# A change to a kernel

A Trainium2 kernel in raw Bass. Each change is traced through the code before it is run; then its result is given, and at the end why.

## The inputs

From the reference program:

~~~python
kernel_name = 'mk_xattn_ffn_d1_seqx_r8_e438d3'
~~~

The reference program's inputs, by name, type and shape:

~~~text
x: float32 [64, 64, 128]
ctx_1024: float32 [64, 64, 128]
mask_BxS2_ff1: float32 [64, 64]
L0_xattn_Wq: float32 [128, 128]
L0_xattn_bq: float32 [128]
L0_xattn_Wk: float32 [128, 128]
L0_xattn_bk: float32 [128]
L0_xattn_Wv: float32 [128, 128]
L0_xattn_bv: float32 [128]
L0_xattn_Wo: float32 [128, 128]
L0_xattn_bo: float32 [128]
L0_ffn_gate_w: float32 [128, 8]
L0_ffn_c_fc: float32 [8, 128, 512]
L0_ffn_fc_bias: float32 [8, 1, 512]
L0_ffn_c_proj: float32 [8, 512, 128]
L0_ffn_proj_bias: float32 [8, 1, 128]
~~~

## The kernel

This version passes the check below. Parts that the changes do not touch are left out, as marked.

~~~python
from contextlib import ExitStack
import concourse.bass as bass
import numpy as np
from concourse import mybir
F32 = mybir.dt.float32
F32R = mybir.dt.float32r
BF16 = mybir.dt.bfloat16
I32 = mybir.dt.int32
U32 = mybir.dt.uint32
ALU = mybir.AluOpType
ACT = mybir.ActivationFunctionType
AX = mybir.AxisListType
P = 128
TG = 4
NOWHERE = 1.0e6
EPS = 1e-5
def wait_before(engine, sem, value, met):
    if not isinstance(value, int):
        value = engine.compute_val(value)
    engine.wait_ge(met, 1)
    engine.wait_ge(sem, value)
def wait_later(engine, sem, value):
    if not isinstance(value, int) or value > 0:
        engine.wait_ge(sem, value)
class Chain:
    def __init__(self, engine, sem, per, turn):
        self.engine, self.sem, self.per, self.base, self.k = engine, sem, per, turn * per, 0
    def step(self, instruction):
        self.k += 1
        instruction.then_inc(self.sem, 1)
        self.engine.wait_ge(self.sem, self.base + self.k)
    def mark(self, instruction):
        self.k += 1
        instruction.then_inc(self.sem, 1)
    def end(self):
        assert self.k == self.per, (self.k, self.per)
def xattn_moe(nc, x, ctx_in, mask, wq, bq, wk, bk, wv, bv, wo, bo, gate_w, c_fc, fc_bias, c_proj, proj_bias, out):
    B, S, D = x.shape
    E, _, HID = c_fc.shape
    N = B * S
    H, DH = 16, D // 16
    PAIRS = H // 2
    GROUPS = N // (TG * P)
    TILES = N // P
    BG = TG * P // S
    TOK = TG * P
    CAP = int(1.25 * N * 2 / E)
    J = CAP // P
    HC = HID // P
    LINE = 2 * N
    ROW = D + 3
    SCALE = float(np.float32(1.0) / np.sqrt(np.float32(DH)))
    LOOPS = (GROUPS - 2) // 2
# ... lines 54 to 57 left out
    lines = nc.dram_tensor("lines", [E * LINE, ROW], F32, kind="Internal").ap()
    lines_fill = lines.rearrange("(e l) r -> e l r", e=E)[:, N:N + CAP, :].rearrange("e (p j) r -> p e (j r)", p=P)
    out_rows = out.rearrange("b s d -> (b s) d")
    with ExitStack() as stack:
        def sb(name, shape, dt=F32):
            return stack.enter_context(nc.sbuf_tensor(name, shape, dt))
        def sem(name):
            return stack.enter_context(nc.semaphore(name))
        bank = [stack.enter_context(nc.psum_tensor(f"bank{i}", [P, 512], F32)) for i in range(8)]
        score_bank, pt_bank, r_bank, o_bank, misc_a, misc_b = bank[0:2], bank[2], bank[3], bank[4:6], bank[6], bank[7]
# ... lines 68 to 70 left out
        before = sb("before", [P, P], BF16)
# ... lines 72 to 102 left out
        xT = sb("xT", [P, TOK])
        cT = sb("cT", [P, TOK])
# ... lines 105 to 110 left out
        total = sb("total", [P, 4, PAIRS])
        recip = sb("recip", [P, 4, PAIRS])
        half_rows = sb("half_rows", [P, 2, DH])
        recip_rows = [sb(f"recip_rows{i}", [P, PAIRS, 2, DH]) for i in range(2)]
        pT = [sb(f"pT{i}", [P, 512]) for i in range(2)]
        rT = sb("rT", [P, 512])
        o_mul = sb("o_mul", [P, 4, 2, S])
        oT = [sb(f"oT{i}", [P, TOK]) for i in range(2)]
        row = [sb(f"row{i}", [P, TG, ROW]) for i in range(2)]
        rows_at = [sb(f"rows_at{i}", [P, TG, 2], I32) for i in range(2)]
        stats2 = sb("stats2", [P, TG, 6])
        aggr2 = sb("aggr2", [P, TG, 2])
        rstd2 = sb("rstd2", [P, 4, TG])
        x2T = sb("x2T", [P, TOK])
        logits = sb("logits", [P, TG, E])
# ... lines 126 to 130 left out
        place = sb("place", [P, TG, 2, E])
# ... lines 132 to 147 left out
        fill = xs[0]
        names = """w_loaded small_loaded x_loaded0 x_loaded ctx_loaded0 ctx_loaded1 k_placed0 k_placed1 mask_placed stats_done ones_made
            consts_made fill_made filled setup v_bias_done out_bias_done heads_made inverted ln1_step rstd1_half rstd1_done rstd2_half centred
            xn_done xT_done cT_done k_done q_done v_done attn_done x2T_done logits_done ranks_done bias_done ffn_loaded keys_cleared0 keys_cleared1 values_cleared
            xT_copied cT_copied k_copied q_copied v_copied x2T_copied biased
            scores_done top_done shifted exp_done sum_step recip_done probsT_done probsT_copied
            heads_done recipT_copied o_step res_done ln2_step rstd2_done row_done
            route_step chosen_done gap_exp place_step scattered0 scattered1
            window_step start_done xs_loaded0 xs_loaded1 fc_loaded0 fc_loaded1 pj_loaded0 pj_loaded1
            xsT_done xsT_step xsT_split fc_step fc_split up_done gelu_done down_done slot_step y_done y_step y_scattered0 y_scattered1
            stored""".split()
        s = {n: sem(n) for n in names}
        x_loaded0, ln1_step = s["x_loaded0"], s["ln1_step"]
        ctx_loaded, k_placed = [s["ctx_loaded0"], s["ctx_loaded1"]], [s["k_placed0"], s["k_placed1"]]
        scattered, xs_loaded = [s["scattered0"], s["scattered1"]], [s["xs_loaded0"], s["xs_loaded1"]]
        fc_loaded, pj_loaded = [s["fc_loaded0"], s["fc_loaded1"]], [s["pj_loaded0"], s["pj_loaded1"]]
        y_scattered = [s["y_scattered0"], s["y_scattered1"]]
        AHEAD = 2
        LN1_STEPS, LN2_STEPS, ROUTE_STEPS, PLACE_STEPS, WINDOW_STEPS, SLOT_STEPS = 7, 8, 11, 7, 6, 6
        MIDDLE = dict(logits=0, choose=1, exp_gap=2, cT=0, xT=1, k=1, q=2, join1=2, attn=3, v=4, residual=5, ranks=5,
                      place=6, join0=6, normalise2=6, x2T=7)
        LAST = dict(logits=0, choose=1, exp_gap=2, ranks=1, place=2, join1=1, attn=2, residual=4, normalise2=5, x2T=5,
                    join0=6, logits1=6, choose1=7, ranks1=7)
        def groups(engine, body):
            body(0, 0, 0, True, False)
            body(1, 0, 1, False, False)
            with engine.Fori(1, GROUPS // 2 - 1) as i:
                body(2 * i, i, 0, False, False)
                body(2 * i + 1, i, 1, False, False)
            body(GROUPS - 2, GROUPS // 2 - 1, 0, False, False)
            body(GROUPS - 1, GROUPS // 2 - 1, 1, False, True)
        def experts(engine, body):
            body(0, 0, 0, False)
            body(1, 0, 1, False)
            with engine.Fori(1, E // 2 - 1) as i:
                body(2 * i, i, 0, False)
                body(2 * i + 1, i, 1, False)
            body(E - 2, E // 2 - 1, 0, False)
            body(E - 1, E // 2 - 1, 1, True)
        block = stack.enter_context(nc.Block())
        @block.sync
        def _(sp):
            def load_ctx(g, par):
                sp.dma_start(ctx_s[par][:, :, :], ctx_v[:, bass.ds(g * TG, TG), :]).then_inc(ctx_loaded[par], 16)
            def store_residual(g):
                wait_before(sp, s["res_done"], g + 1, s["consts_made"])
                sp.dma_start(out_v[:, bass.ds(g * TG, TG), :], res[:, bass.ds(g * TG, TG), :]).then_inc(s["stored"], 16)
            def place_keys(g, par):
                wait_before(sp, s["k_copied"], g + 1, s["consts_made"])
                for pair in range(PAIRS):
                    r = slice(2 * DH * pair, 2 * DH * (pair + 1))
                    sp.dma_start(k_blk[par][r, pair, :], kT[r, :]).then_inc(k_placed[par], 16)
# ... lines 200 to 205 left out
            sp.dma_start(fc_b[:, :], fc_bias).then_inc(s["ffn_loaded"], 16)
            sp.dma_start(pj_b[:, :, :], proj_bias.rearrange("e a d -> a e d").to_broadcast([P, E, D])).then_inc(s["ffn_loaded"], 16)
            sp.wait_ge(s["setup"], 4)
            sp.wait_ge(s["consts_made"], 1)
# ... lines 210 to 212 left out
            place_keys(0, 0)
            def body(g, half, par, first, last):
                if not (last or first):
                    wait_before(sp, s["cT_done"], g, s["consts_made"])
                    load_ctx(g + 1, 1 - par)
                if not last:
                    if not first:
                        wait_before(sp, s["scores_done"], BG * g, s["consts_made"])
                    place_keys(g + 1, 1 - par)
                if not first:
                    store_residual(g - 1)
            groups(sp, body)
            store_residual(GROUPS - 1)
            def load_weights(e, par):
                sp.dma_start(fc_s[par][:, :], c_fc.rearrange("e d h -> d e h")[:, bass.ds(e, 1), :].rearrange("d e h -> d (e h)")
                             ).then_inc(fc_loaded[par], 16)
                sp.dma_start(pj_s[par][:, :, :], c_proj.rearrange("e (c p) d -> p e c d", p=P)[:, bass.ds(e, 1), :, :]
                             .rearrange("p e c d -> p (e c) d")).then_inc(pj_loaded[par], 16)
            def window_start(e):
                return sp.value_load(start_i[0:1, bass.ds(e, 1)], min_val=0, max_val=E * LINE - CAP)
            def load_window(par, start):
                sp.dma_start(xs[par][:, :, :].rearrange("p j r -> p (j r)"),
                             lines[bass.ds(start, CAP), :].rearrange("(p j) r -> p (j r)", p=P)).then_inc(xs_loaded[par], 16)
# ... lines 236 to 253 left out
        def _(pool):
# ... lines 255 to 265 left out
            def rstd(variance, half, out_, n, gate, done):
                pool.tensor_tensor(half, variance, eps_t[:, 0:n], ALU.add).then_inc(s["rstd1_half"], 1)
                pool.wait_ge(s["rstd1_half"], gate)
                pool.tensor_tensor(out_, half, half_t[:, 0:n], ALU.pow).then_inc(done, 1)
            def normalise1(g, par, loop=True):
                wait_later(pool, s["xT_done"], g - 1)
                x_g = res[:, bass.ds(g * TG, TG), :]
                m, q = (a[:, bass.ds(g * TG, TG)].rearrange("p (t b) -> p t b", b=1).to_broadcast([P, TG, D]) for a in (mean1, rstd1))
                pool.tensor_tensor(xn[par][:, :, :], x_g, m, ALU.subtract).then_inc(s["centred"], 1)
                pool.wait_ge(s["centred"], g)
                pool.tensor_tensor(xn[par][:, :, :], xn[par][:, :, :], q, ALU.mult).then_inc(s["xn_done"], 1)
            def bias_residual(g, read=False):
                if not read:
                    wait_before(pool, s["centred"], g, s["consts_made"])
                r = res[:, bass.ds(g * TG, TG), :]
                pool.tensor_tensor(r, r, out_bias[:, :].rearrange("p (a d) -> p a d", a=1).to_broadcast([P, TG, D]), ALU.add).then_inc(s["biased"], 1)
            pool.wait_ge(ln1_step, LN1_STEPS)
            rstd(ln[:, 1, 0:TG], ln[:, 2, 0:TG], ln[:, 3, 0:TG], TG, 1, s["rstd1_done"])
# ... lines 284 to 302 left out
            for e in range(E):
                pool.dma_start(lines_fill[:, e, :], fill[:, :, :].rearrange("p j r -> p (j r)")).then_inc(s["filled"], 16)
            def route(g, half, par, tiles=range(TG)):
                wait_before(pool, s["place_step"], PLACE_STEPS * (g + 1), s["consts_made"])
                for t in tiles:
                    for k in range(2):
                        pool.indirect_dma_start(
                            lines, bass.IndirectOffsetOnAxis(ap=rows_at[par][:, t, k:k + 1], axis=0), row[par][:, t, :], None,
                            bounds_check=E * LINE - 1, oob_is_err=False).then_inc(scattered[par], 16)
            def power2(g):
                pool.wait_ge(s["ln2_step"], LN2_STEPS * (g + 1))
                wait_later(pool, s["row_done"], g)
                pool.tensor_tensor(rstd2[:, 2, :], aggr2[:, :, 0], minus_t[:, :], ALU.mult)
                rstd(aggr2[:, :, 1], rstd2[:, 0, :], rstd2[:, 1, :], TG, g + 3, s["rstd2_half"])
                pool.wait_ge(s["rstd2_half"], g + 1)
                pool.tensor_tensor(rstd2[:, 3, :], rstd2[:, 1, :], rstd2[:, 2, :], ALU.mult).then_inc(s["rstd2_done"], 1)
            pool.wait_ge(s["out_bias_done"], 2)
            pool.wait_ge(s["xn_done"], 1)
            bias_residual(0, True)
            bias_residual(1)
            def body(g, half, par, first, last):
                if not (isinstance(g, int) and g + 2 >= GROUPS):
                    normalise1(g + 2, par)
                    bias_residual(g + 2)
                if isinstance(g, int) and g == 1:
                    pool.wait_ge(s["filled"], 16 * E)
                if last:
                    route(g - 2, half - 1, par)
                if not first:
                    power2(g - 1)
                if not (last or isinstance(g, int) and g < 2):
                    route(g - 2, half - 1, par)
            groups(pool, body)
            route(GROUPS - 2, 0, 0, range(0, TG // 2))
            power2(GROUPS - 1)
            route(GROUPS - 2, 0, 0, range(TG // 2, TG))
            route(GROUPS - 1, 0, 1)
            def scatter(e, half, par, last):
                pool.wait_ge(s["slot_step"], SLOT_STEPS * (e + 1))
                wait_later(pool, y_scattered[1 - par], 16 * J * (half + par))
                for j in range(J):
                    if j % 4 == 0:
                        wait_before(pool, s["y_done"], 3 * e + j // 4 + 1, s["consts_made"])
                    pool.indirect_dma_start(
                        out_rows, bass.IndirectOffsetOnAxis(ap=y_at[par][:, j:j + 1], axis=0), y_s[par][:, j, :], None,
                        bounds_check=N - 1, oob_is_err=False, compute_op=ALU.add).then_inc(y_scattered[par], 16)
            pool.wait_ge(s["stored"], 16 * GROUPS)
            experts(pool, scatter)
            for par in range(2):
                pool.wait_ge(y_scattered[par], 16 * J * E // 2)
        @block.scalar
        def _(act):
            for i, b_ in enumerate((bq, bk, bv)):
                act.dma_start(cols[:, i:i + 1], b_.rearrange("(p a) -> p a", a=1)).then_inc(s["small_loaded"], 16)
            act.dma_start(mask_in[:, :], mask).then_inc(s["small_loaded"], 16)
            act.dma_start(bo_b[:, :], bo.rearrange("(a d) -> a d", a=1).to_broadcast([P, D])).then_inc(s["small_loaded"], 16)
            act.dma_start(gate_s[:, :], gate_w).then_inc(s["small_loaded"], 16)
            def copy(dst, src, done, **bias):
                act.activation(dst, src, ACT.Identity, **bias).then_inc(done, 1)
            def copy_cT(g):
                act.wait_ge(s["cT_done"], g + 1)
                wait_later(act, s["v_done"], g)
                copy(cT[:, :], misc_a[:, :], s["cT_copied"])
            def copy_xT(g):
                act.wait_ge(s["xT_done"], g + 1)
                wait_later(act, s["q_done"], g)
                copy(xT[:, :], misc_b[:, :], s["xT_copied"])
            def copy_k(g, half, par):
                act.wait_ge(s["k_done"], g + 1)
                wait_later(act, k_placed[1 - par], 16 * PAIRS * (half if par == 0 else half + 1))
                copy(kT[:, :], misc_a[:, :], s["k_copied"], bias=cols[:, 1:2])
            def copy_q(g, par):
                act.wait_ge(s["q_done"], g + 1)
                for h2 in range(2):
                    copy(q_blk[par][:, :, h2, :], misc_a[:, :].rearrange("p (b q) -> p b q", b=BG), s["q_copied"],
                         bias=q_bias[:, h2:h2 + 1], scale=q_scale[:, h2:h2 + 1])
            def copy_v(g, par):
                act.wait_ge(s["v_done"], g + 1)
                for pp in range(2):
                    r = slice(S * pp, S * (pp + 1))
                    copy(v_blk[par][r, :, :, pp, :].rearrange("k b j c -> k (b j) c"),
                         misc_a[r, :].rearrange("k (a c) -> k a c", c=2 * DH), s["v_copied"])
            def exp(n, k):
                act.wait_ge(s["shifted"], n + 1)
                act.activation(probs[k % 4][:, :, :], probs[k % 4][:, :, :], ACT.Exp).then_inc(s["exp_done"], 1)
            def copy_probsT(n, b, first):
                act.wait_ge(s["probsT_done"], n + 1)
                if not (first and b < 2):
                    act.wait_ge(s["heads_done"], n - 1)
                copy(pT[b % 2][:, :], pt_bank[:, :], s["probsT_copied"])
            def copy_recipT(quad, first):
                act.wait_ge(s["heads_done"], 4 * (quad + 1))
                if not first:
                    act.wait_ge(s["o_step"], 2 * quad)
                copy(rT[:, :], r_bank[:, :], s["recipT_copied"])
            def copy_x2T(g):
                act.wait_ge(s["x2T_done"], g + 1)
                wait_later(act, s["logits_done"], g)
                copy(x2T[:, :], misc_a[:, :], s["x2T_copied"])
            def normalise2(g, half, par):
                act.wait_ge(s["rstd2_done"], g + 1)
                wait_later(act, scattered[par], 16 * 2 * TG * half)
                for t in range(TG):
                    last = act.activation(row[par][:, t, 0:D], res[:, bass.ds(g * TG + t, 1), :].rearrange("p a d -> p (a d)"),
                                          ACT.Identity, bias=rstd2[:, 3, t:t + 1], scale=rstd2[:, 1, t:t + 1])
                last.then_inc(s["row_done"], 1)
            def exp_gap(g):
                act.wait_ge(s["chosen_done"], g + 1)
                act.activation(gap[:, 1, :], gap[:, 0, :], ACT.Exp).then_inc(s["gap_exp"], 1)
# ... lines 412 to 419 left out
            for n in range(AHEAD):
                exp(n, n)
            def body(g, half, par, first, last):
                for b in range(BG):
                    n = BG * g + b
                    at = LAST if last else MIDDLE
                    copy_probsT(n, b, first)
                    if b == 1 and not first:
                        copy_recipT(2 * g - 1, False)
                    if b == 5:
                        copy_recipT(2 * g, first)
                    if b == at["exp_gap"] and not (isinstance(g, int) and g < 2):
                        exp_gap(g - 2)
                    if not (last and b >= BG - AHEAD):
                        exp(n + AHEAD, b + AHEAD)
                    if not last:
                        if b == at["cT"]:
                            copy_cT(g + 1)
                        if b == at["xT"]:
                            copy_xT(g + 1)
                        if b == at["k"]:
                            copy_k(g + 1, half if par == 0 else half + 1, 1 - par)
                        if b == at["q"]:
                            copy_q(g + 1, 1 - par)
                        if b == at["v"]:
                            copy_v(g + 1, 1 - par)
                    if not first:
                        if b == at["normalise2"]:
                            normalise2(g - 1, half if par == 1 else half - 1, 1 - par)
                        if b == at["x2T"]:
                            copy_x2T(g - 1)
# ... lines 451 to 457 left out
            def gelus(e, half, par, last):
                act.wait_ge(s["bias_done"], e + 1)
                for c in range(HC):
                    for i, (a, b) in enumerate(((0, 512), (512, 1024), (1024, CAP))):
                        act.wait_ge(s["up_done"], 3 * HC * e + 3 * c + i + 1)
                        act.activation(hT[:, c, a:b], bank[(3 * c + i) % 4][:, 0:b - a], ACT.Gelu,
                                       bias=fc_e[par][:, c:c + 1]).then_inc(s["gelu_done"], 1)
            experts(act, gelus)
        @block.vector
        def _(dve):
            v = nc.vector
            v.memset(mask_rows[:, :, :], 0.0).then_inc(s["setup"], 1)
            def ln1(t0, t1, turn):
                ch = Chain(dve, ln1_step, LN1_STEPS, turn)
                m, var, tmp = ln[:, 0, t0:t1], ln[:, 1, t0:t1], ln[:, 2, t0:t1]
                st = stats[:, t0:t1, :]
                ch.step(v.tensor_tensor(m, st[:, :, 1], st[:, :, 4], ALU.add))
                ch.step(v.tensor_scalar(m, m, 0.5, None, ALU.mult))
                ch.step(v.tensor_tensor(tmp, st[:, :, 1], m, ALU.subtract))
                ch.step(v.tensor_tensor(tmp, tmp, tmp, ALU.mult))
                ch.step(v.tensor_tensor(var, st[:, :, 2], st[:, :, 5], ALU.add))
                ch.step(v.tensor_scalar(var, var, 1.0 / D, None, ALU.mult))
                ch.step(v.tensor_tensor(var, var, tmp, ALU.add))
                ch.end()
# ... lines 482 to 494 left out
            dve.wait_ge(s["out_bias_done"], 1)
            v.tensor_scalar(q_scale[:, :], q_scale[:, :], SCALE, None, ALU.mult).then_inc(s["setup"], 1)
            dve.wait_ge(s["setup"], 2)
            dve.wait_ge(s["small_loaded"], 16 * 6)
            v.tensor_scalar(q_bias[:, :], q_scale[:, :], cols[:, 0:1], None, ALU.mult).then_inc(s["setup"], 1)
            mch = Chain(dve, s["window_step"], 6, 0)
            mch.step(v.tensor_scalar(mask_f[:, 0, :], mask_in[:, :], -1.0, 1.0, ALU.mult, ALU.add))
# ... lines 502 to 509 left out
            v.memset(three_ones[0:3, :], 1.0).then_inc(s["ones_made"], 1)
            v.memset(half_rows[:, :, :], 0.0).then_inc(s["heads_made"], 1)
            dve.wait_ge(s["heads_made"], 1)
            for h2 in range(2):
                v.memset(half_rows[S * h2:S * (h2 + 1), h2, :], 1.0).then_inc(s["heads_made"], 1)
            dve.wait_ge(s["heads_made"], 3)
            dve.wait_ge(s["x_loaded"], 16)
# ... lines 517 to 520 left out
            dve.wait_ge(s["attn_done"], 1)
            v.tensor_tensor(out_bias[:, :], misc_b[:, 0:D], bo_b[:, :], ALU.add).then_inc(s["out_bias_done"], 1)
            def top_of(n, k):
                dve.wait_ge(s["scores_done"], n + 1)
                sc = score_bank[k % 2][:, :].rearrange("p (a k) -> p a k", k=S)
                v.reduce_max(top[:, k % 4, :], sc, AX.X).then_inc(s["top_done"], 1)
            def shift(n, k):
                sc = score_bank[k % 2][:, :].rearrange("p (a k) -> p a k", k=S)
                wait_later(dve, s["probsT_done"], n - 3)
                dve.wait_ge(s["top_done"], n + 1)
                v.tensor_tensor(probs[k % 4][:, :, :], sc,
                                top[:, k % 4, :].rearrange("p (a b) -> p a b", b=1).to_broadcast([P, PAIRS, S]),
                                ALU.subtract).then_inc(s["shifted"], 1)
            def sums(n, k):
                dve.wait_ge(s["exp_done"], n + 1)
                v.reduce_sum(total[:, k % 4, :], probs[k % 4][:, :, :], AX.X).then_inc(s["sum_step"], 1)
            def invert(n, k):
                dve.wait_ge(s["sum_step"], n + 1)
                v.reciprocal(recip[:, k % 4, :], total[:, k % 4, :]).then_inc(s["inverted"], 1)
            def spread(n, k):
                wait_later(dve, s["heads_done"], n - 1)
                dve.wait_ge(s["inverted"], n + 1)
                v.tensor_tensor(recip_rows[k % 2][:, :, :, :].rearrange("p a h c -> p a (h c)"),
                                recip[:, k % 4, :].rearrange("p (a b) -> p a b", b=1).to_broadcast([P, PAIRS, 2 * DH]),
                                half_rows[:, :, :].rearrange("p (b h) c -> p b (h c)", b=1).to_broadcast([P, PAIRS, 2 * DH]),
                                ALU.mult).then_inc(s["recip_done"], 1)
            def join_heads(quad, par, q2):
                dve.wait_ge(s["recipT_copied"], quad + 1)
                v.tensor_tensor(o_mul[:, :, :, :].rearrange("p b h q -> p (b h q)"), o_bank[q2][:, :], rT[:, :], ALU.mult).then_inc(s["o_step"], 1)
                dve.wait_ge(s["o_step"], 2 * quad + 1)
                v.tensor_tensor(oT[par][:, q2 * 256:(q2 + 1) * 256].rearrange("p (b q) -> p b q", b=4),
                                o_mul[:, :, 0, :], o_mul[:, :, 1, :], ALU.add).then_inc(s["o_step"], 1)
            def residual(g):
                dve.wait_ge(s["attn_done"], g + 2)
                dve.wait_ge(s["biased"], g + 1)
                r = res[:, bass.ds(g * TG, TG), :]
                v.tensor_tensor(r, misc_b[:, :].rearrange("p (t d) -> p t d", t=TG), r, ALU.add).then_inc(s["res_done"], 1)
                wait_before(dve, s["res_done"], g + 1, s["setup"])
                ch = Chain(dve, s["ln2_step"], LN2_STEPS, g)
                for t in range(TG):
                    ch.mark(v.bn_stats(stats2[:, t, :], res[:, bass.ds(g * TG + t, 1), :].rearrange("p a d -> p (a d)")))
                wait_before(dve, s["ln2_step"], ch.base + TG, s["setup"])
                for t in range(TG):
                    ch.mark(v.bn_aggr(aggr2[:, t, :], stats2[:, t, :]))
                ch.end()
            def choose(g):
                dve.wait_ge(s["logits_done"], g + 1)
                ch = Chain(dve, s["route_step"], ROUTE_STEPS, g)
                ch.mark(v.tensor_copy(logits[:, :, :].rearrange("p t e -> p (t e)"), misc_b[:, 0:TG * E]))
                wait_before(dve, s["route_step"], ch.base + 1, s["setup"])
                for t in range(TG):
                    ch.mark(v.max(best[:, t, :], logits[:, t, :]))
                wait_before(dve, s["route_step"], ch.base + 1 + TG, s["setup"])
                for t in range(TG):
                    ch.mark(v.max_index(best_at[:, t, :], best[:, t, :], logits[:, t, :]))
                dve.wait_ge(s["route_step"], ch.base + 1 + 2 * TG)
                wait_later(dve, s["ranks_done"], g)
                ch.step(v.tensor_tensor(chosen[:, :, :, :],
                                        best_at[:, :, 0:2].rearrange("p t (k a) -> p t k a", a=1).to_broadcast([P, TG, 2, E]),
                                        iota8[:, :].rearrange("p (a b e) -> p a b e", a=1, b=1).to_broadcast([P, TG, 2, E]), ALU.is_equal))
                v.tensor_tensor(gap[:, 0, :], best[:, :, 1], best[:, :, 0], ALU.subtract).then_inc(s["chosen_done"], 1)
                ch.mark(v.tensor_tensor(signed[:, :, :, :].rearrange("p t k e -> p t (k e)"), chosen[:, :, :, :].rearrange("p t k e -> p t (k e)"),
                                        sign[:, :, :].rearrange("p k e -> p (k e)").rearrange("p (a c) -> p a c", a=1).to_broadcast([P, TG, 2 * E]), ALU.mult))
                ch.end()
            def place_rows(g, half, par):
                dve.wait_ge(s["ranks_done"], g + 1)
                ch = Chain(dve, s["place_step"], PLACE_STEPS, g)
                nr = next_row[:, :, :].rearrange("p k e -> p (k e)")
                ch.step(v.tensor_tensor(place[:, :, :, :].rearrange("p t k e -> p t (k e)"),
                                        misc_b[:, 0:TG * 2 * E].rearrange("p (t c) -> p t c", t=TG),
                                        nr.rearrange("p (a c) -> p a c", a=1).to_broadcast([P, TG, 2 * E]), ALU.add))
                ch.step(v.tensor_tensor(place[:, :, :, :], place[:, :, :, :], chosen[:, :, :, :], ALU.mult))
                ch.step(v.reduce_sum(place_f[:, :, :], place[:, :, :, :], AX.X))
                v.tensor_copy(rows_at[par][:, :, :], place_f[:, :, :])
                ch.mark(v.tensor_tensor(nr, misc_b[:, TG * 2 * E:(TG + 1) * 2 * E], nr, ALU.add))
                dve.wait_ge(s["gap_exp"], g + 1)
                ch.step(v.tensor_scalar(gap[:, 2, :], gap[:, 1, :], 1.0, None, ALU.add))
                ch.step(v.reciprocal(row[par][:, :, D], gap[:, 2, :]))
                v.tensor_copy(row[par][:, :, D + 2], number[:, bass.ds(g * TG, TG)])
                ch.mark(v.tensor_tensor(row[par][:, :, D + 1], row[par][:, :, D], gap[:, 1, :], ALU.mult))
                ch.end()
# ... lines 602 to 604 left out
            def body(g, half, par, first, last):
                for b in range(BG):
                    n = BG * g + b
                    at = LAST if last else MIDDLE
                    more = not (last and b >= BG - AHEAD)
                    late = not (isinstance(g, int) and g < 2)
                    if more:
                        top_of(n + AHEAD, b + AHEAD)
                    if not (first and b == 0):
                        spread(n - 1, b + BG - 1)
                    if b == at["residual"] and not first:
                        residual(g - 1)
                    sums(n, b)
                    if more:
                        shift(n + AHEAD, b + AHEAD)
                    invert(n, b)
                    if b == at["choose"] and late:
                        choose(g - 2)
                    if b == at["place"] and late:
                        place_rows(g - 2, half - 1, par)
                    if b == at["join1"] and not first:
                        join_heads(2 * g - 1, 1 - par, 1)
                    if b == at["join0"]:
                        join_heads(2 * g, par, 0)
                    if last and b == at["choose1"]:
                        choose(g - 1)
            groups(dve, body)
            spread(BG * GROUPS - 1, BG - 1)
            place_rows(GROUPS - 2, 0, 0)
            join_heads(2 * GROUPS - 1, 1, 1)
            residual(GROUPS - 1)
            choose(GROUPS - 1)
            place_rows(GROUPS - 1, 0, 1)
            wch = Chain(dve, s["window_step"], WINDOW_STEPS, 1)
            wch.step(v.tensor_scalar(first_f[:, :], middle[:, :], -float(CAP), None, ALU.add))
            wch.step(v.tensor_scalar(n_all[:, :], next_row[:, 0, :], 1.0, None, ALU.add))
# ... lines 641 to 646 left out
            def split_weights(e, half, par):
                high, low = (part[:, :] for part in fc_r[par])
                dve.wait_ge(fc_loaded[par], 16 * (half + 1))
                v.tensor_copy(high, fc_s[par][:, :]).then_inc(s["fc_step"], 1)
                v.tensor_copy(fc_e[par][:, :], fc_b[:, bass.ds(e * HC, HC)]).then_inc(s["bias_done"], 1)
                dve.wait_ge(s["fc_step"], e + 1)
                v.tensor_tensor(low, fc_s[par][:, :], high, ALU.subtract).then_inc(s["fc_split"], 1)
            def split_tokens(e, par, i):
                a, b = 512 * i, min(512 * (i + 1), CAP)
                high, low = (part[:, a:b] for part in xsT[par])
                dve.wait_ge(s["xsT_done"], 3 * e + i + 1)
                wait_later(dve, s["up_done"], 3 * HC * (e - 1))
                v.tensor_copy(high, bank[4 + i % 2][:, 0:b - a]).then_inc(s["xsT_step"], 1)
                dve.wait_ge(s["xsT_step"], 3 * e + i + 1)
                v.tensor_tensor(low, bank[4 + i % 2][:, 0:b - a], high, ALU.subtract).then_inc(s["xsT_split"], 1)
            def weigh(e, par, i):
                j0, j1 = 4 * i, min(4 * i + 4, J)
                n = j1 - j0
                dve.wait_ge(s["down_done"], J * e + j1)
                v.tensor_tensor(y_s[par][:, j0:j1, :], bank[6 + i % 2][:, 0:n * D].rearrange("p (j d) -> p j d", j=n),
                                pj_b[:, bass.ds(e, 1), :].to_broadcast([P, n, D]), ALU.add).then_inc(s["y_step"], 1)
                dve.wait_ge(s["y_step"], 3 * e + i + 1)
                v.tensor_tensor(y_s[par][:, j0:j1, :], y_s[par][:, j0:j1, :],
                                slot_w[par][:, j0:j1].rearrange("p (j a) -> p j a", a=1).to_broadcast([P, n, D]), ALU.mult).then_inc(s["y_done"], 1)
            def weigh_slots(e, half, par):
                wait_later(dve, y_scattered[par], 16 * J * half)
# ... lines 673 to 684 left out
            def expert(e, half, par, last):
                weigh_slots(e, half, par)
                if not last:
                    nh = half if par == 0 else half + 1
                    split_weights(e + 1, nh, 1 - par)
                    split_tokens(e + 1, 1 - par, 0)
                    split_tokens(e + 1, 1 - par, 1)
                weigh(e, par, 0)
                if not last:
                    split_tokens(e + 1, 1 - par, 2)
                weigh(e, par, 1)
                weigh(e, par, 2)
# ... lines 697 to 702 left out
        def _(pe):
            mm = nc.tensor.matmul
            def transposed(dst, src, done):
                for t in range(TG):
                    last = nc.tensor.transpose(dst[:, t * P:(t + 1) * P], src[:, t, 0:D], ident[:, :])
                last.then_inc(done, 1)
            def task_cT(g, par, ctx_count):
                pe.wait_ge(ctx_loaded[par], 16 * ctx_count)
                transposed(misc_a, ctx_s[par], s["cT_done"])
            def task_xT(g, par):
                pe.wait_ge(s["xn_done"], g + 1)
                transposed(misc_b, xn[par], s["xT_done"])
            def task_k(g):
                pe.wait_ge(s["cT_copied"], g + 1)
                mm(misc_a[:, :], wk_s, cT[:, :], start=True, stop=True).then_inc(s["k_done"], 1)
            def task_q(g):
                pe.wait_ge(s["xT_copied"], g + 1)
                pe.wait_ge(s["k_copied"], g + 1)
                mm(misc_a[:, :], wq_s, xT[:, :], start=True, stop=True).then_inc(s["q_done"], 1)
            def task_v(g):
                pe.wait_ge(s["q_copied"], 2 * (g + 1))
                w = wv_s.rearrange("p (j a c) -> p j a c", a=2, c=2 * DH)
                for b in range(BG):
                    for pp in range(2):
                        last = mm(misc_a[S * pp:S * (pp + 1), b * S:(b + 1) * S].rearrange("k (j c) -> k j c", j=TG),
                                  cT[:, b * S:(b + 1) * S], w[:, :, pp, :], start=True, stop=True)
                last.then_inc(s["v_done"], 1)
            def task_attn(g, par):
                pe.wait_ge(s["o_step"], 4 * (g + 1))
                for t in range(TG):
                    last = mm(misc_b[:, t * D:(t + 1) * D], oT[par][:, t * P:(t + 1) * P], wo_s, start=True, stop=True)
                last.then_inc(s["attn_done"], 1)
            def task_x2T(g, par):
                pe.wait_ge(s["row_done"], g + 1)
                transposed(misc_a, row[par], s["x2T_done"])
            def task_logits(g):
                pe.wait_ge(s["x2T_copied"], g + 1)
                pe.wait_ge(s["res_done"], g + 1)
                for t in range(TG):
                    for h in range(2):
                        last = mm(misc_b[S * h:S * (h + 1), t * E:(t + 1) * E], x2T[:, t * P + S * h:t * P + S * (h + 1)], gate_s[:, :],
                                  start=True, stop=True)
                last.then_inc(s["logits_done"], 1)
            def task_ranks(g):
                pe.wait_ge(s["route_step"], ROUTE_STEPS * (g + 1))
                c = 2 * E
                sg = signed[:, :, :, :].rearrange("p t k e -> p (t k e)")
                mm(misc_b[:, 0:TG * c], before[:, :], sg, start=True, stop=False, skip_group_check=True)
                for d in range(1, TG):
                    mm(misc_b[:, d * c:TG * c], all_ones[:, :], sg[:, 0:(TG - d) * c], start=False, stop=False, skip_group_check=True)
                for t in range(TG):
                    last = mm(misc_b[:, TG * c:(TG + 1) * c], all_ones[:, :], sg[:, t * c:(t + 1) * c],
                              start=False, stop=t == TG - 1, skip_group_check=True)
                last.then_inc(s["ranks_done"], 1)
            def scores(n, b, par):
                wait_later(pe, s["shifted"], n - 1)
                m = mask_rows[:, bass.ds(n, 1), :].to_broadcast([P, PAIRS, S])
                bank_ = score_bank[b % 2][:, :].rearrange("p (a k) -> p a k", k=S)
                mm(bank_, three_ones[:, :], m, start=True, stop=False)
                mm(bank_, q_blk[par][:, b, :, :].rearrange("p h q -> p (h q)"), k_blk[par][:, :, b * S:(b + 1) * S],
                   start=False, stop=True).then_inc(s["scores_done"], 1)
            def group_placed(half, par):
                pe.wait_ge(s["q_copied"], 2 * (2 * half + par + 1))
                pe.wait_ge(k_placed[par], 16 * PAIRS * (half + 1))
            def transpose_probs(n, b, first):
                pe.wait_ge(s["exp_done"], n + 1)
                if not (first and b == 0):
                    pe.wait_ge(s["probsT_copied"], n)
                for j in range(4):
                    last = nc.tensor.transpose(pt_bank[:, j * P:(j + 1) * P],
                                               probs[b % 4][:, 2 * j:2 * j + 2, :].rearrange("p a k -> p (a k)"), ident[:, :])
                last.then_inc(s["probsT_done"], 1)
            def heads(n, b, par, quad):
                pe.wait_ge(s["probsT_copied"], n + 1)
                q, into = b % 4, o_bank[b // 4]
                if q == 0:
                    wait_later(pe, s["o_step"], 2 * (quad - 1))
                    wait_later(pe, s["recipT_copied"], quad)
                for j in range(4):
                    mm(into[32 * j:32 * (j + 1), q * P:(q + 1) * P], v_blk[par][:, b, j, :, :].rearrange("k a c -> k (a c)"),
                       pT[b % 2][:, j * P:(j + 1) * P], start=True, stop=True)
                pe.wait_ge(s["recip_done"], n + 1)
                nc.tensor.transpose(r_bank[:, q * P:(q + 1) * P], recip_rows[b % 2][:, :, :, :].rearrange("p a h c -> p (a h c)"),
                                    ident[:, :]).then_inc(s["heads_done"], 1)
            pe.wait_ge(s["consts_made"], 5)
            task_xT(0, 0)
# ... lines 789 to 793 left out
            pe.wait_ge(s["small_loaded"], 16 * 6)
            mm(misc_b[:, 0:D], cols[:, 2:3].to_broadcast([P, P]), wo_s, start=True, stop=True).then_inc(s["attn_done"], 1)
            pe.wait_ge(s["v_copied"], 2)
            pe.wait_ge(s["ones_made"], 2)
# ... lines 798 to 801 left out
            def body(g, half, par, first, last):
                nh, np_ = (half, 1) if par == 0 else (half + 1, 0)
                for b in range(BG):
                    n = BG * g + b
                    if b < BG - AHEAD - 1:
                        scores(n + AHEAD + 1, b + AHEAD + 1, par)
                    elif not last:
                        if b == BG - AHEAD - 1:
                            group_placed(nh, np_)
                        scores(n + AHEAD + 1, b + AHEAD + 1 - BG, np_)
                    transpose_probs(n, b, first)
                    if b == 0:
                        if not first:
                            heads(n - 1, BG - 1, 1 - par, None)
                    else:
                        heads(n - 1, b - 1, par, 2 * g + (b - 1) // 4)
                    at = LAST if last else MIDDLE
                    late = not (isinstance(g, int) and g < 2)
                    if b == at["logits"] and late:
                        wait_later(pe, s["place_step"], PLACE_STEPS * (g - 2))
                        task_logits(g - 2)
                    if not last:
                        if b == at["cT"]:
                            wait_later(pe, s["x2T_copied"], g - 1)
                            task_cT(g + 1, 1 - par, nh + 1)
                        if b == at["xT"]:
                            if first:
                                pe.wait_ge(s["out_bias_done"], 2)
                            wait_later(pe, s["route_step"], ROUTE_STEPS * (g - 1))
                            task_xT(g + 1, 1 - par)
                        if b == at["k"]:
                            task_k(g + 1)
                        if b == at["q"]:
                            task_q(g + 1)
                        if b == at["v"]:
                            task_v(g + 1)
                    if last and b == at["ranks"]:
                        task_ranks(g - 2)
                    if b == at["attn"] and not first:
                        if last:
                            pe.wait_ge(s["place_step"], PLACE_STEPS * (g - 1))
                        else:
                            pe.wait_ge(s["xT_copied"], g + 2)
                        task_attn(g - 1, 1 - par)
                    if not last and b == at["ranks"] and late:
                        pe.wait_ge(s["res_done"], g)
                        task_ranks(g - 2)
                    if b == at["x2T"] and not first:
                        pe.wait_ge(s["v_copied"], 2 * (g + 1) if last else 2 * (g + 2))
                        task_x2T(g - 1, 1 - par)
                    if last and b == at["logits1"]:
                        task_logits(g - 1)
                    if last and b == at["ranks1"]:
                        task_ranks(g - 1)
            groups(pe, body)
            heads(BG * GROUPS - 1, BG - 1, 1, None)
            g = GROUPS - 1
            pe.wait_ge(s["place_step"], PLACE_STEPS * g)
            task_attn(g, 1)
            task_x2T(g, 1)
            pe.wait_ge(s["res_done"], g + 1)
            task_logits(g)
            task_ranks(g)
            def slots_T(e, half, par, i):
                pe.wait_ge(xs_loaded[par], 16 * (half + 1))
                wait_later(pe, s["xsT_split"], 3 * e + (1 if i == 2 else 0))
                for j in range(4 * i, min(4 * i + 4, J)):
                    last = nc.tensor.transpose(bank[4 + i % 2][:, (j - 4 * i) * P:(j - 4 * i + 1) * P], xs[par][:, j, 0:D], ident[:, :])
                last.then_inc(s["xsT_done"], 1)
# ... lines 871 to 894 left out
            def expert(e, half, par, last):
                nh = half if par == 0 else half + 1
                up(e, par)
                if not last:
                    slots_T(e + 1, nh, 1 - par, 0)
                    slots_T(e + 1, nh, 1 - par, 1)
                pe.wait_ge(pj_loaded[par], 16 * (half + 1))
                down(e, par, range(0, 4))
                if not last:
                    slots_T(e + 1, nh, 1 - par, 2)
                down(e, par, range(4, J))
# ... lines 906 to 908 left out
_INS = ["x", "ctx_1024", "mask_BxS2_ff1", "L0_xattn_Wq", "L0_xattn_bq", "L0_xattn_Wk", "L0_xattn_bk", "L0_xattn_Wv",
        "L0_xattn_bv", "L0_xattn_Wo", "L0_xattn_bo", "L0_ffn_gate_w", "L0_ffn_c_fc", "L0_ffn_fc_bias",
        "L0_ffn_c_proj", "L0_ffn_proj_bias"]
def kernel(**inputs):
# ... lines 913 to 916 left out
    for name in _INS:
# ... lines 918 to 922 left out
        args.append(nc.dram_tensor(f"in_{name}", a.shape, mybir.dt.from_np(a.dtype), kind="ExternalInput").ap())
    shape = inputs["x"].shape
    args.append(nc.dram_tensor("out_x", shape, F32, kind="ExternalOutput").ap())
# ... lines 926 to 929 left out
~~~

## The check

Each version is built for the chip and then run in the instruction-level simulator with its race detector on. The run must end, and the outputs must be finite and agree with the reference within bounds. A version can fail by a data race, a semaphore race, a deadlock, NaN or inf, wrong values, a read of memory that it has not written, or a refusal by the build. The simulator fills memory that was never written with NaN and refuses most reads of bytes that still belong to an earlier tile.

## Change 1, to the kernel above

~~~diff
--- before.py
+++ after.py
@@ -114,7 +114,7 @@
         recip_rows = [sb(f"recip_rows{i}", [P, PAIRS, 2, DH]) for i in range(2)]
         pT = [sb(f"pT{i}", [P, 512]) for i in range(2)]
         rT = sb("rT", [P, 512])
-        o_mul = sb("o_mul", [P, 4, 2, S])
+        o_mul = [sb(f"o_mul{i}", [P, 4, 2, S]) for i in range(2)]
         oT = [sb(f"oT{i}", [P, TOK]) for i in range(2)]
         row = [sb(f"row{i}", [P, TG, ROW]) for i in range(2)]
         rows_at = [sb(f"rows_at{i}", [P, TG, 2], I32) for i in range(2)]
@@ -151,7 +151,7 @@
             xn_done xT_done cT_done k_done q_done v_done attn_done x2T_done logits_done ranks_done bias_done ffn_loaded keys_cleared0 keys_cleared1 values_cleared
             xT_copied cT_copied k_copied q_copied v_copied x2T_copied biased
             scores_done top_done shifted exp_done sum_step recip_done probsT_done probsT_copied
-            heads_done recipT_copied o_step res_done ln2_step rstd2_done row_done
+            heads_done recipT_copied o_scaled o_joined res_done ln2_step rstd2_done row_done
             route_step chosen_done gap_exp place_step scattered0 scattered1
             window_step start_done xs_loaded0 xs_loaded1 fc_loaded0 fc_loaded1 pj_loaded0 pj_loaded1
             xsT_done xsT_step xsT_split fc_step fc_split up_done gelu_done down_done slot_step y_done y_step y_scattered0 y_scattered1
@@ -164,8 +164,8 @@
         y_scattered = [s["y_scattered0"], s["y_scattered1"]]
         AHEAD = 2
         LN1_STEPS, LN2_STEPS, ROUTE_STEPS, PLACE_STEPS, WINDOW_STEPS, SLOT_STEPS = 7, 8, 11, 7, 6, 6
-        MIDDLE = dict(logits=0, choose=1, exp_gap=2, cT=0, xT=1, k=1, q=2, join1=2, attn=3, v=4, residual=5, ranks=5,
-                      place=6, join0=6, normalise2=6, x2T=7)
+        MIDDLE = dict(logits=0, choose=1, exp_gap=2, cT=0, xT=1, k=1, q=2, join1=2, attn=3, v=4, ranks=2, place=3, residual=5,
+                      join0=6, normalise2=6, x2T=7)
         LAST = dict(logits=0, choose=1, exp_gap=2, ranks=1, place=2, join1=1, attn=2, residual=4, normalise2=5, x2T=5,
                     join0=6, logits1=6, choose1=7, ranks1=7)
         def groups(engine, body):
@@ -320,20 +320,39 @@
             pool.wait_ge(s["xn_done"], 1)
             bias_residual(0, True)
             bias_residual(1)
+            def spread(n, k):
+                wait_later(pool, s["heads_done"], n - 1)
+                pool.wait_ge(s["inverted"], n + 1)
+                pool.tensor_tensor(recip_rows[k % 2][:, :, :, :].rearrange("p a h c -> p a (h c)"),
+                                   recip[:, k % 4, :].rearrange("p (a b) -> p a b", b=1).to_broadcast([P, PAIRS, 2 * DH]),
+                                   half_rows[:, :, :].rearrange("p (b h) c -> p b (h c)", b=1).to_broadcast([P, PAIRS, 2 * DH]),
+                                   ALU.mult).then_inc(s["recip_done"], 1)
+            def join_heads(quad, par, q2):
+                pool.wait_ge(s["o_scaled"], quad + 1)
+                pool.tensor_tensor(oT[par][:, q2 * 256:(q2 + 1) * 256].rearrange("p (b q) -> p b q", b=4),
+                                   o_mul[q2][:, :, 0, :], o_mul[q2][:, :, 1, :], ALU.add).then_inc(s["o_joined"], 1)
             def body(g, half, par, first, last):
-                if not (isinstance(g, int) and g + 2 >= GROUPS):
-                    normalise1(g + 2, par)
-                    bias_residual(g + 2)
-                if isinstance(g, int) and g == 1:
-                    pool.wait_ge(s["filled"], 16 * E)
-                if last:
-                    route(g - 2, half - 1, par)
-                if not first:
-                    power2(g - 1)
-                if not (last or isinstance(g, int) and g < 2):
-                    route(g - 2, half - 1, par)
+                at = LAST if last else MIDDLE
+                for b in range(BG):
+                    n = BG * g + b
+                    if b >= TG and not (isinstance(g, int) and g < 2):
+                        route(g - 2, half - 1, par, (b - TG,))
+                    spread(n, b)
+                    if b == at["join1"] and not first:
+                        join_heads(2 * g - 1, 1 - par, 1)
+                    if b == at["join0"]:
+                        join_heads(2 * g, par, 0)
+                    if not (isinstance(g, int) and g + 2 >= GROUPS):
+                        if b == 0:
+                            normalise1(g + 2, par)
+                        if b == 1:
+                            bias_residual(g + 2)
+                    if b == at["residual"] and not first:
+                        power2(g - 1)
+            pool.wait_ge(s["filled"], 16 * E)
             groups(pool, body)
             route(GROUPS - 2, 0, 0, range(0, TG // 2))
+            join_heads(2 * GROUPS - 1, 1, 1)
             power2(GROUPS - 1)
             route(GROUPS - 2, 0, 0, range(TG // 2, TG))
             route(GROUPS - 1, 0, 1)
@@ -393,7 +412,7 @@
             def copy_recipT(quad, first):
                 act.wait_ge(s["heads_done"], 4 * (quad + 1))
                 if not first:
-                    act.wait_ge(s["o_step"], 2 * quad)
+                    act.wait_ge(s["o_scaled"], quad)
                 copy(rT[:, :], r_bank[:, :], s["recipT_copied"])
             def copy_x2T(g):
                 act.wait_ge(s["x2T_done"], g + 1)
@@ -537,19 +556,10 @@
             def invert(n, k):
                 dve.wait_ge(s["sum_step"], n + 1)
                 v.reciprocal(recip[:, k % 4, :], total[:, k % 4, :]).then_inc(s["inverted"], 1)
-            def spread(n, k):
-                wait_later(dve, s["heads_done"], n - 1)
-                dve.wait_ge(s["inverted"], n + 1)
-                v.tensor_tensor(recip_rows[k % 2][:, :, :, :].rearrange("p a h c -> p a (h c)"),
-                                recip[:, k % 4, :].rearrange("p (a b) -> p a b", b=1).to_broadcast([P, PAIRS, 2 * DH]),
-                                half_rows[:, :, :].rearrange("p (b h) c -> p b (h c)", b=1).to_broadcast([P, PAIRS, 2 * DH]),
-                                ALU.mult).then_inc(s["recip_done"], 1)
-            def join_heads(quad, par, q2):
+            def scale_heads(quad, q2):
                 dve.wait_ge(s["recipT_copied"], quad + 1)
-                v.tensor_tensor(o_mul[:, :, :, :].rearrange("p b h q -> p (b h q)"), o_bank[q2][:, :], rT[:, :], ALU.mult).then_inc(s["o_step"], 1)
-                dve.wait_ge(s["o_step"], 2 * quad + 1)
-                v.tensor_tensor(oT[par][:, q2 * 256:(q2 + 1) * 256].rearrange("p (b q) -> p b q", b=4),
-                                o_mul[:, :, 0, :], o_mul[:, :, 1, :], ALU.add).then_inc(s["o_step"], 1)
+                wait_later(dve, s["o_joined"], quad - 1)
+                v.tensor_tensor(o_mul[q2][:, :, :, :].rearrange("p b h q -> p (b h q)"), o_bank[q2][:, :], rT[:, :], ALU.mult).then_inc(s["o_scaled"], 1)
             def residual(g):
                 dve.wait_ge(s["attn_done"], g + 2)
                 dve.wait_ge(s["biased"], g + 1)
@@ -610,8 +620,6 @@
                     late = not (isinstance(g, int) and g < 2)
                     if more:
                         top_of(n + AHEAD, b + AHEAD)
-                    if not (first and b == 0):
-                        spread(n - 1, b + BG - 1)
                     if b == at["residual"] and not first:
                         residual(g - 1)
                     sums(n, b)
@@ -623,15 +631,14 @@
                     if b == at["place"] and late:
                         place_rows(g - 2, half - 1, par)
                     if b == at["join1"] and not first:
-                        join_heads(2 * g - 1, 1 - par, 1)
+                        scale_heads(2 * g - 1, 1)
                     if b == at["join0"]:
-                        join_heads(2 * g, par, 0)
+                        scale_heads(2 * g, 0)
                     if last and b == at["choose1"]:
                         choose(g - 1)
             groups(dve, body)
-            spread(BG * GROUPS - 1, BG - 1)
             place_rows(GROUPS - 2, 0, 0)
-            join_heads(2 * GROUPS - 1, 1, 1)
+            scale_heads(2 * GROUPS - 1, 1)
             residual(GROUPS - 1)
             choose(GROUPS - 1)
             place_rows(GROUPS - 1, 0, 1)
@@ -728,7 +735,7 @@
                                   cT[:, b * S:(b + 1) * S], w[:, :, pp, :], start=True, stop=True)
                 last.then_inc(s["v_done"], 1)
             def task_attn(g, par):
-                pe.wait_ge(s["o_step"], 4 * (g + 1))
+                pe.wait_ge(s["o_joined"], 2 * (g + 1))
                 for t in range(TG):
                     last = mm(misc_b[:, t * D:(t + 1) * D], oT[par][:, t * P:(t + 1) * P], wo_s, start=True, stop=True)
                 last.then_inc(s["attn_done"], 1)
@@ -776,7 +783,7 @@
                 pe.wait_ge(s["probsT_copied"], n + 1)
                 q, into = b % 4, o_bank[b // 4]
                 if q == 0:
-                    wait_later(pe, s["o_step"], 2 * (quad - 1))
+                    wait_later(pe, s["o_scaled"], quad - 1)
                     wait_later(pe, s["recipT_copied"], quad)
                 for j in range(4):
                     mm(into[32 * j:32 * (j + 1), q * P:(q + 1) * P], v_blk[par][:, b, j, :, :].rearrange("k a c -> k (a c)"),
@@ -818,7 +825,6 @@
                     at = LAST if last else MIDDLE
                     late = not (isinstance(g, int) and g < 2)
                     if b == at["logits"] and late:
-                        wait_later(pe, s["place_step"], PLACE_STEPS * (g - 2))
                         task_logits(g - 2)
                     if not last:
                         if b == at["cT"]:
@@ -835,17 +841,15 @@
                             task_q(g + 1)
                         if b == at["v"]:
                             task_v(g + 1)
-                    if last and b == at["ranks"]:
+                    if b == at["ranks"] and late:
+                        if not last:
+                            pe.wait_ge(s["xT_copied"], g + 2)
                         task_ranks(g - 2)
                     if b == at["attn"] and not first:
-                        if last:
-                            pe.wait_ge(s["place_step"], PLACE_STEPS * (g - 1))
-                        else:
+                        if not last:
                             pe.wait_ge(s["xT_copied"], g + 2)
+                        wait_later(pe, s["place_step"], PLACE_STEPS * (g - 1))
                         task_attn(g - 1, 1 - par)
-                    if not last and b == at["ranks"] and late:
-                        pe.wait_ge(s["res_done"], g)
-                        task_ranks(g - 2)
                     if b == at["x2T"] and not first:
                         pe.wait_ge(s["v_copied"], 2 * (g + 1) if last else 2 * (g + 2))
                         task_x2T(g - 1, 1 - par)
~~~

### Trace

1. Hunks in order.
 - `o_mul` becomes two SBUF tensors `[P, 4, 2, S]`.
 - Semaphore `o_step` is replaced by `o_scaled` and `o_joined`.
 - `MIDDLE`: `ranks` moves from 5 to 2 and `place` from 6 to 3.
 - Pool: gains `spread` and the add of `join_heads`. The body becomes a loop over b, with one `route` tile at each of b=4..7, `normalise1` at 0, `bias_residual` at 1 and `power2` at `residual`. The `filled` wait moves before `groups`, and the tail gains a join.
 - ACT: `copy_recipT` waits on `o_scaled`.
 - DVE: loses `spread`; `scale_heads` replaces the multiply.
 - PE: `task_attn` and `heads` use the new counts. `task_logits` loses a `place_step` wait. `ranks` now precedes `attn` and loses its `res_done` wait. `attn` gains `place_step`.

2. New operands. S=64, BG=8, PAIRS=8, TG=4. Pool `spread` touches `recip`, `half_rows` and `recip_rows`; pool `join_heads` touches `o_mul` and `oT`. All come from `sb`, so no GpSimd operand is in PSUM. The PSUM read of `o_bank[q2]` stays on DVE, as one PSUM input with `rT` in SBUF. Growth is 2048 bytes per partition; the total cannot be formed because allocations are left out.

3. `half_rows` was written and read on DVE and is now read by Pool. Pool waits `inverted >= n + 1`. The first `inverted` increment follows `dve.wait_ge(s["heads_made"], 3)` in DVE order, so the memsets have completed before it.

4. `recip_rows[n%2]`: `spread(n)` waits `heads_done >= n-1`, which is heads 0..n-2, the last reader of that slot. `heads(n)` waits `recip_done >= n+1`. Both directions hold. For n=0 and n=1 the wait is skipped and the slots are fresh.

5. `recip[n%4]`: can `invert(n+4)` overwrite it before Pool has read slot n? `invert(n+4)` follows `exp_done >= n+5`. ACT issues `exp(n+4)` in iteration n+2, after `copy_probsT(n+2)`, which waits `heads_done >= n+1`. That needs `heads(n)`, which waited `recip_done >= n+1`, so `spread(n)` is complete. With n=0, `copy_probsT(2)` is not covered by `first and b < 2`, so its wait exists. The same chain orders `invert(n)` before `sums(n+4)` rewrites `total[n%4]`, which replaces the removed DVE wait on `inverted`.

6. Quads. `scale_heads(quad)` waits `o_joined >= quad-1`, so join(quad-2), the last reader of `o_mul[q2]`, is done. Join waits `o_scaled >= quad+1`. Joins run 0, 1, 2, ... (2g-1 at join1, 2g at join0, the final one in the tail), so the counts match. `heads` at q=0 waits `o_scaled >= quad-1`: scale(quad-2) has read that `o_bank`. `copy_recipT(quad)` waits `o_scaled >= quad`: scale(quad-1) has read `rT`. The old counts 2(quad-1) and 2·quad map to these exactly.

7. `oT[par]`: the writer is now Pool. Is `task_attn(g-2)` finished when join(2g) writes? Pool's wait is met by DVE's `scale_heads(2g)` at b=6, and DVE has already passed `residual(g-1)` at b=5 with `attn_done >= g+1`. The preloop matmul gives 1 and attn(g-1) gives g+1, so attn(g-2) is done. For join(2g-1), DVE has passed residual(g-2), which covers attn(g-3). `task_attn(g-1)` waits `o_joined >= 2g`, so both halves are written.

8. `misc_b` in a middle group g.
 - b=0: logits(g-2), after `res_done >= g-1`.
 - b=1: xT(g+1), after `route_step >= 11(g-1)`, so choose(g-2) has read the logits.
 - b=2: ranks(g-2), after `xT_copied >= g+2`.
 - b=3: attn(g-1), after `place_step >= 7(g-1)`, which covers place_rows(g-2).
 - Next b=0: logits(g-1), after `res_done >= g`.
 The removed `place_step >= 7(g-2)` before logits(g-2) is already implied by attn(g-2) in the previous group. The removed `res_done >= g` would now refer to an attn issued later, and the prior one is covered by the logits wait.

9. `misc_b` at the ends. g=0: xT(1) waits `out_bias_done`. g=1: no logits or ranks; attn(0) waits `xT_copied >= 3`, with `place_step` value 0 skipped. g=2: logits(0) waits `res_done >= 1`, ranks(0) waits `xT_copied >= 4`, attn(1) waits `place_step >= 7`. Last group: logits@0, ranks@1 (waits `route_step`), attn@2 (waits `place_step`), logits1@6 (waits `res_done >= g`), ranks1@7. Tail: `place_step >= 7g` precedes attn.

10. Earlier ranks and `gap`. `place_rows(g-2)` at DVE b=3 waits `gap_exp >= g-1`, from ACT b=2, which waits `chosen_done` from DVE b=1. Could the next `exp_gap` overwrite `gap[:, 1]` under the final multiply? The next choose waits for logits, issued after attn waited the full `place_step`. That is ordered.

11. Row slots. `place_rows(g-2)` rewrites `rows_at[par]`, read by the scatters of g-4. Its `ranks_done` wait chains back through choose, logits, x2T and `row_done` to `normalise2(g-2)`, which waits `scattered[par]` for all earlier groups of that parity. Eight DMAs per group still give `16 * 2 * TG`; b=4..7 supplies tiles 0..3 once each. The tail routes G-2 in two halves, then G-1; bodies cover 0..G-3.

12. Deadlock, middle group. Pool b=4 blocks on place_rows(g-2) at DVE b=3. That needs ranks at PE b=2, after heads(8g+1), which needs spread(8g+1) at Pool b=1. PE b=2 also needs `xT_copied` from ACT b=1. Nothing there needs Pool b=4. PE b=3 attn needs join(2g-1) at Pool b=2, which needs DVE b=2, whose `recipT_copied >= 2g` comes from ACT b=1 after heads(8g-1) at PE b=0. Pool b=5 `power2(g-1)` needs residual(g-1) at DVE b=5, which needs attn at PE b=3. ACT b=6 `normalise2` comes after it.

13. Deadlock, last group and tail. Place@2 needs ranks@1; Pool routes from b=4. `power2` at b=4 precedes `normalise2` at b=5, and PE x2T at b=5 waits `row_done`, while ACT needs only transpose(8g+5), issued earlier in PE b=5. In the tail, DVE does place_rows(G-2), then scale; Pool routes, joins, then `power2`; PE attn waits `o_joined >= 2G` before residual(G-1). No cycle. The ACT tail is left out, and this rests on it still issuing the last `copy_recipT`.

14. Moved Pool work. `normalise1(g+2)` waits `xT_done >= g+1`, produced in group g-1, and is needed by xT(g+2) in group g+1. `bias_residual` keeps its wait on `centred`. `filled` depends only on DMAs already issued. The order of `rstd1_half` and `rstd2_half` increments is unchanged. `aggr2` is safe: residual(g) waits for attn(g), issued after x2T(g-1) waited `row_done`, which follows `power2(g-1)`.

15. Weighing. No unordered access, wrong count or cycle was found. The riskiest new access is Pool's read of `recip[:, k % 4, :]` against DVE's `invert(n+4)`, closed by `act.wait_ge(s["heads_done"], n - 1)` in `copy_probsT`. Next is Pool's write of `oT`, closed by DVE's `attn_done` wait before `scale_heads`. Remaining doubt lies in the unseen SBUF total and left-out tails. The forecast is a pass.

Verdict before the run: it passes the check (chance of passing: 88 in 100).

### Result

The version passed the check.

## Why change 1 passed

A near version read memory that it had not written, or went out of bounds:

~~~text
RuntimeError: Attempt to read data for sbuf tensor rows_at1 (id: 71) accessed memory that's uninitialized
~~~

From that version to this one (the hunks that bear on the fault; 4 others are left out):

~~~diff
--- before.py
+++ after.py
@@ -336,9 +336,5 @@
                 for b in range(BG):
                     n = BG * g + b
-                    if isinstance(g, int) and g == 2 and b == 0:
-                        pool.wait_ge(s["filled"], 16 * E)
-                    if b < TG and not (isinstance(g, int) and g < 3):
-                        route(g - 3, half - 2 if par == 0 else half - 1, 1 - par, (b,))
-                    if last and b >= TG:
+                    if b >= TG and not (isinstance(g, int) and g < 2):
                         route(g - 2, half - 1, par, (b - TG,))
                     spread(n, b)
~~~

The easiest break is the first `Fori` trip, where g is a loop value equal to 2. A guard with `isinstance(g, int)` is decided while the program is written, so it cannot skip that trip. `if b >= TG and not (isinstance(g, int) and g < 2): route(g - 2, half - 1, par, (b - TG,))` is right there: it gives `route(0, 0, 0)`, and `wait_before` demands `place_step >= 7`, met only after `rows_at[0]` is written.

The near version had `not (isinstance(g, int) and g < 3)` with `route(g - 3, ..., 1 - par, (b,))`. In the g = 2 trip this becomes route(-1) on `rows_at[1]`. Its wait is 7 * (-1 + 1) = 0, which holds at once. `place_rows(1)`, first writer of `rows_at[1]`, runs in group 3. The message names `rows_at1`; the only reader of it in the printed code is that indirect DMA's offset operand.

The near version's `g == 2` guard on `filled` also cannot fire inside the loop. The passing version waits for `filled` unconditionally before `groups(pool, body)`.

The deciding rule comes from the code (Python guards against loop values) and the message (an unwritten read).

On a chip. No chip run of this version is shown, and a pass in the simulator leaves that open.

The trace in hindsight. The forecast was right. Step 11 carried the place the near run exposes, "bodies cover 0..G-3", but it did not test the `isinstance` guard on the first looped trip; the range is still correct on recount (g = 2 gives 0, g = G-1 gives G-3).

Step 13, "ACT needs only transpose(8g+5)", is false: at b = 5 ACT also waits `heads_done >= 8g + 4` in `copy_recipT`, `shifted >= 8g + 8` in `exp`, and `rstd2_done >= g`. PE work through b = 4, with DVE and Pool work, meets them, so no cycle follows.

The SBUF total in step 2 and the ACT tail in step 13 rested on left-out lines. The pass settles both for the checker.

To carry over. When work is delayed by more groups in a loop whose first groups are peeled, evaluate the first looped trip with its real value: an `isinstance(g, int)` guard does not cover it, and a wait computed from group -1 is 0.
